# Criss-cross attention: projections, joint row and column softmax, residual add

A Trainium2 kernel in raw Bass, and a series of changes to it. Each change is traced through the code, then its result is given.

For each batch, the kernel splits chunks of `X` into high and low halves in `x_split`, projects keys, queries and values on the tensor engine, and computes row energies as it goes. It then reloads keys and queries as `KQ`, computes column energies in groups of four columns, and keeps unnormalised exponentials in `e_dram`. Maxima and sums of both directions are merged in `st` into two factors kept in `mx`. Two attention passes, columns then rows, load `Pe` and `V` in rings of three, scale, transpose, multiply, and add the result into `X`. The three buffer sets `x_split`/`v_out`, `KQ` and `V`/`Pe`/`Pt`/`st` share SBUF space, and every hand-over between engines is a counted semaphore, some of them raised by `START` in advance.

## The inputs

The reference program's inputs, by name, type and shape:

~~~text
x: float32 [8, 512, 96, 96]
L0_conv_Wq: float32 [64, 512]
L0_conv_bq: float32 [64]
L0_conv_Wk: float32 [64, 512]
L0_conv_bk: float32 [64]
L0_conv_Wv: float32 [512, 512]
L0_conv_bv: float32 [512]
L0_conv_gamma: float32 [1]
~~~

## The kernel

This version passes the check below.

~~~python
from contextlib import ExitStack
import concourse.bass as bass
from concourse import mybir
ALU = mybir.AluOpType
ACT = mybir.ActivationFunctionType
AX_X = mybir.AxisListType.X
F32 = mybir.dt.float32
F32R = mybir.dt.float32r
P = 128
N = 96
POS = N * N
ROWS = 4
CP = ROWS * N
CHUNKS = N // ROWS
PAIRS = CHUNKS // 2
TILES = CP // P
SUB = 2
SP_ = SUB * N
SUBS = N // SUB
ERING = 4
GROUP = 4
GROUPS = N // GROUP
RING = 3
TRIPLES = CHUNKS // RING
WIDE = 128
def criss_cross_attention(nc, x, wqk_t, wv_t, bqk, bv, gamma, out):
    B, C = x.shape[0], x.shape[1]
    CT = C // P
    CQ = wqk_t.shape[1] // 2
    assert x.shape[2] == N and x.shape[3] == N and C % P == 0 and 2 * CQ == P and CP % P == 0
    v_dram = nc.dram_tensor("v_scratch", (B, POS, C), F32, kind="Internal").ap()
    kq_dram = nc.dram_tensor("kq_scratch", (B, 2, CQ, POS), F32, kind="Internal").ap()
    e_dram = nc.dram_tensor("e_scratch", (2, B, N, N, N), F32, kind="Internal").ap()
    x_v = x.rearrange("b (t p) h w -> b p t (h w)", p=P)
    out_v = out.rearrange("b (t p) h w -> b p t (h w)", p=P)
    v_by_column = v_dram.rearrange("b (g w) c -> b g w c", g=N)
    v_by_row = v_dram.rearrange("b (h u) c -> b u h c", h=N)
    ctx = ExitStack()
    with ctx:
        def sb(name, shape, dt=F32, at=None):
            return (at or ctx).enter_context(nc.sbuf_tensor(name, shape, dt))
        def sem(name):
            return ctx.enter_context(nc.semaphore(name))
        X = sb("X", [P, CT, POS])
        Wv_hi = sb("Wv_hi", [P, CT, C], F32R)
        Wv_lo = sb("Wv_lo", [P, CT, C], F32R)
        Wqk_hi = sb("Wqk_hi", [P, CT, P], F32R)
        Wqk_lo = sb("Wqk_lo", [P, CT, P], F32R)
        bqk_sb = sb("bqk_sb", [P, 1])
        gamma_sb = sb("gamma_sb", [P, 1])
        kq = sb("kq", [P, 2, SP_])
        E = sb("E", [N, RING * GROUP, N])
        E_rows = E[:, 0:ERING * SUB, :].rearrange("p (e r) n -> p e r n", r=SUB)
        E_cols = E[:, :, :].rearrange("p (e r) n -> p e r n", r=GROUP)
        mx = sb("mx", [N, 2, N])
        zs = sb("zs", [N, 2, N])
        with ExitStack() as s1:
            x_split = sb("x_split", [P, 2, 2, CT, CP], F32R, s1)
            ident_ = sb("ident_", [N, N], F32, s1)
            gap = sb("gap", [P, POS - 4 * CT * CP - N - (TILES + 1) * C], F32, s1)
            v_out = sb("v_out", [P, TILES, C], F32, s1)
            bv_row = sb("bv_row", [P, C], F32, s1)
        with ExitStack() as s2:
            KQ = sb("KQ", [P, POS], F32, s2)
        with ExitStack() as s3:
            V = sb("V", [P, RING, ROWS, C], F32, s3)
            ident = sb("ident", [N, N], F32, s3)
            Pe = sb("Pe", [N, RING, ROWS, N], F32, s3)
            Pt = sb("Pt", [P, RING, CP + WIDE - N], F32, s3)
            st = sb("st", [N, 4, N], F32, s3)
        slot_rows = 2 * CT * CP // N
        ident_row = 2 * slot_rows
        gap_rows = (gap.shape[1]) // N
        bank = [ctx.enter_context(nc.psum_tensor(f"bank{i}", [P, 512], F32)) for i in range(8)]
        v_ps, kq_ps, e_ps = bank[0:2], bank[2:4], bank[4:6]
        ce_ps = bank[5:8]
        t_ps, f_ps, o_ps = bank[2:5], bank[5], bank[6:8] + bank[0:2]
        RAW_V, RAW_QK = slice(POS - CT * C, POS), slice(POS - CT * P, POS)
        consts_in = sem("consts_in")
        kq_padded = sem("kq_padded")
        w_hi_made = sem("w_hi_made")
        w_lo_made = sem("w_lo_made")
        x_in = [sem(f"x_in{j}") for j in range(2)]
        bv_in = sem("bv_in")
        x_hi_made = sem("x_hi_made")
        x_lo_made = sem("x_lo_made")
        v_summed = sem("v_summed")
        v_evicted = sem("v_evicted")
        v_stored = [sem(f"v_stored{j}") for j in range(TILES)]
        kq_summed = sem("kq_summed")
        kq_evicted = sem("kq_evicted")
        kq_stored = sem("kq_stored")
        sync_stages = sem("sync_stages")
        kq_in = sem("kq_in")
        e_summed = sem("e_summed")
        e_maxed = sem("e_maxed")
        e_shifted = sem("e_shifted")
        e_exped = sem("e_exped")
        e_stored = [sem(f"e_stored{j}") for j in range(ERING)]
        q_gathered = sem("q_gathered")
        c_summed = sem("c_summed")
        c_maxed = sem("c_maxed")
        c_shifted = sem("c_shifted")
        c_exped = sem("c_exped")
        pool_passed = sem("pool_passed")
        c_masked = sem("c_masked")
        c_stored = [sem(f"c_stored{j}") for j in range(RING)]
        z_summed = sem("z_summed")
        ident_made = sem("ident_made")
        st_turned = sem("st_turned")
        st_step = sem("st_step")
        st_exped = sem("st_exped")
        f_turned = sem("f_turned")
        f_made = sem("f_made")
        v_in = [sem(f"v_in{j}") for j in range(RING)]
        p_in = [sem(f"p_in{j}") for j in range(RING)]
        pt_padded = sem("pt_padded")
        v_padded = [sem(f"v_padded{j}") for j in range(RING)]
        p_scaled = sem("p_scaled")
        p_turned = sem("p_turned")
        pt_made = sem("pt_made")
        o_summed = sem("o_summed")
        o_added = sem("o_added")
        out_stored = [sem(f"out_stored{j}") for j in range(2)]
        def g_no(b, along, p, c):
            return b * (2 * CHUNKS) + CHUNKS * along + p * RING + c
        ST_STEPS = 8
        START = {x_in[0]: 16, x_in[1]: 16, kq_stored: 16, **{s: 16 for s in v_stored + e_stored + c_stored},
                 out_stored[0]: 16 * PAIRS, out_stored[1]: 16 * PAIRS,
                 kq_evicted: 3, v_evicted: 2, v_summed: TILES + 1, e_shifted: 2, c_shifted: 3, e_summed: 1,
                 c_summed: 2, pt_made: 3, p_turned: 3, o_summed: 2 * ROWS + 1, o_added: 4}
        def past(s, n):
            return n + START[s]
        block = ctx.enter_context(nc.Block())
        @block.sync
        def _(sp):
            for s in (*x_in, *v_stored, kq_stored, *e_stored, *c_stored, *out_stored):
                sp.sem_inc(s, START[s])
            sp.dma_start(X[:, 0, RAW_V].rearrange("p (t n) -> p t n", t=CT),
                         wv_t.rearrange("(t p) n -> p t n", p=P)).then_inc(consts_in, 16)
            sp.dma_start(X[:, 1, RAW_QK].rearrange("p (t n) -> p t n", t=CT),
                         wqk_t.rearrange("(t p) n -> p t n", p=P)).then_inc(consts_in, 16)
            sp.dma_start(bqk_sb[:, :], bqk).then_inc(consts_in, 16)
            sp.dma_start(gamma_sb[:, :], gamma.to_broadcast((P, 1))).then_inc(consts_in, 16)
            def load_x(b, p, c):
                j, n = c % 2, p + c // 2
                sp.wait_ge(x_in[j], past(x_in[j], 16 * (b * PAIRS + n)))
                sp.wait_ge(out_stored[j], past(out_stored[j], 16 * ((b - 1) * PAIRS + n + 1)))
                at = bass.ds((p * 2 + c) * CP, CP)
                sp.dma_start(X[:, :, at], x_v[b, :, :, at]).then_inc(x_in[j], 16)
            def store_v(b, p, c, s):
                sp.wait_ge(v_evicted, past(v_evicted, b * (TILES * CHUNKS) + p * (2 * TILES) + TILES * c + s + 1))
                sp.dma_start(v_dram[b, bass.ds(p * (2 * CP) + (TILES * c + s) * P, P), :], v_out[:, s, :])\
                    .then_inc(v_stored[s], 16)
            def store_kq(b, p, c, v):
                u = 2 * c + v
                sp.wait_ge(kq_evicted, past(kq_evicted, b * SUBS + p * 4 + u + 1))
                sp.dma_start(kq_dram[b, :, :, bass.ds((p * 4 + u) * SP_, SP_)].rearrange("t c n -> c t n"),
                             kq[0:CQ, :, :]).then_inc(kq_stored, 16)
            def store_e(b, p, c, v):
                u = 2 * c + v
                sp.wait_ge(e_exped, b * SUBS + p * 4 + u + 1)
                sp.dma_start(e_dram[1, b, :, bass.ds((p * 4 + u) * SUB, SUB), :], E_rows[:, u % ERING, :, :])\
                    .then_inc(e_stored[u % ERING], 16)
            def load_kq(b, first_row, rows):
                at = slice(first_row * N, (first_row + rows) * N)
                sp.dma_start(KQ[:, at], kq_dram[b, :, :, at].rearrange("t c n -> (t c) n")).then_inc(kq_in, 16)
            def store_c(b, p, c):
                sp.wait_ge(c_masked, b * GROUPS + p * RING + c + 1)
                sp.dma_start(e_dram[0, b, :, bass.ds((p * RING + c) * GROUP, GROUP), :], E_cols[:, c, :, :])\
                    .then_inc(c_stored[c], 16)
            def load_attention(b, along, p, c, free=False):
                g = g_no(b, along, p, c)
                at = bass.ds((p * RING + c) * ROWS, ROWS)
                if not free:
                    sp.wait_ge(p_turned, past(p_turned, g - 2))
                sp.dma_start(Pe[:, c, :, :], e_dram[along, b, :, at, :]).then_inc(p_in[c], 16)
                if not free:
                    sp.wait_ge(o_summed, past(o_summed, (g - 2) * ROWS))
                sp.dma_start(V[0:N, c, :, :], (v_by_row if along else v_by_column)[b, :, at, :])\
                    .then_inc(v_in[c], 16)
            def store_out(b, p, c):
                sp.wait_ge(o_added, past(o_added, (b * (2 * CHUNKS) + CHUNKS + p * 2 + c + 1) * ROWS))
                at = bass.ds((p * 2 + c) * CP, CP)
                sp.dma_start(out_v[b, :, :, at], X[:, :, at]).then_inc(out_stored[c % 2], 16)
            def next_x(b, p, c, drains):
                load_x(b, p, c)
                if drains:
                    store_out(b - 1, p, c + 2)
            def first_stage(b, drains):
                next_x(b, 0, 2, drains)
                sp.wait_ge(o_summed, past(o_summed, b * (2 * CHUNKS * ROWS)))
                sp.dma_start(bv_row[:, :], bv.to_broadcast((P, C))).then_inc(bv_in, 16)
                def stores(p, c, drains=False, x_too=True):
                    store_kq(b, p, c, 0)
                    if x_too:
                        next_x(b, p, c + 3, drains)
                    store_v(b, p, c, 0)
                    store_v(b, p, c, 1)
                    store_kq(b, p, c, 1)
                    store_e(b, p, c, 0)
                    store_v(b, p, c, 2)
                    store_e(b, p, c, 1)
                with sp.Fori(0, PAIRS - 3) as p:
                    for c in range(2):
                        stores(p, c, drains)
                for c in range(3):
                    stores(PAIRS - 3, c, drains and c == 0)
                for c in range(3, 5):
                    stores(PAIRS - 3, c, x_too=False)
                sp.wait_ge(v_summed, past(v_summed, (b + 1) * (TILES * CHUNKS) - TILES))
                sp.sem_inc(sync_stages, 1)
                load_kq(b, 0, slot_rows)
                store_kq(b, PAIRS - 1, 1, 0)
                store_v(b, PAIRS - 1, 1, 0)
                load_kq(b, ident_row + 1, gap_rows)
                store_v(b, PAIRS - 1, 1, 1)
                store_kq(b, PAIRS - 1, 1, 1)
                store_e(b, PAIRS - 1, 1, 0)
                store_v(b, PAIRS - 1, 1, 2)
                sp.wait_ge(v_summed, past(v_summed, (b + 1) * (TILES * CHUNKS)))
                sp.sem_inc(sync_stages, 1)
                load_kq(b, slot_rows, slot_rows)
                store_e(b, PAIRS - 1, 1, 1)
            def other_stages(b, last):
                for s in range(TILES):
                    sp.wait_ge(v_stored[s], past(v_stored[s], (b + 1) * (16 * CHUNKS)))
                sp.sem_inc(sync_stages, 1)
                sp.wait_ge(kq_stored, past(kq_stored, (b + 1) * (16 * SUBS)))
                load_kq(b, ident_row + 1 + gap_rows, N - ident_row - 1 - gap_rows)
                sp.wait_ge(st_turned, b + 1)
                load_kq(b, ident_row, 1)
                with sp.Fori(0, TRIPLES - 1) as p:
                    for c in range(RING):
                        store_c(b, p, c)
                store_c(b, TRIPLES - 1, 0)
                sp.wait_ge(c_summed, past(c_summed, (b + 1) * (2 * GROUPS)))
                sp.sem_inc(sync_stages, 1)
                load_attention(b, 0, 0, 0, free=True)
                store_c(b, TRIPLES - 1, 1)
                load_attention(b, 0, 0, 1, free=True)
                store_c(b, TRIPLES - 1, 2)
                load_attention(b, 0, 0, 2, free=True)
                for j in range(ERING):
                    sp.wait_ge(e_stored[j], past(e_stored[j], (b + 1) * (16 * SUBS // ERING)))
                sp.sem_inc(sync_stages, 1)
                for j in range(RING):
                    sp.wait_ge(c_stored[j], past(c_stored[j], (b + 1) * (16 * TRIPLES)))
                sp.sem_inc(sync_stages, 1)
                with sp.Fori(1, TRIPLES) as p:
                    for c in range(RING):
                        load_attention(b, 0, p, c)
                if last:
                    for c in range(RING):
                        load_attention(b, 1, 0, c)
                    with sp.Fori(0, CHUNKS // (2 * RING) - 1) as p:
                        for c in range(2 * RING):
                            load_attention(b, 1, p * 2 + 1 + c // RING, c % RING)
                            store_out(b, p * RING, c)
                    for c in range(RING):
                        load_attention(b, 1, TRIPLES - 1, c)
                        store_out(b, PAIRS - RING, c)
                    for c in range(RING):
                        store_out(b, PAIRS - RING, RING + c)
                else:
                    with sp.Fori(0, TRIPLES - 1) as p:
                        for c in range(RING):
                            load_attention(b, 1, p, c)
                    load_attention(b, 1, TRIPLES - 1, 0)
                    store_out(b, 0, 0)
                    load_attention(b, 1, TRIPLES - 1, 1)
                    store_out(b, 0, 1)
                    next_x(b + 1, 0, 0, True)
                    load_attention(b, 1, TRIPLES - 1, 2)
                    next_x(b + 1, 0, 1, True)
            for c in range(2):
                load_x(0, 0, c)
            sp.wait_ge(w_hi_made, 2)
            sp.wait_ge(w_lo_made, 2)
            first_stage(0, False)
            with sp.Fori(0, B - 1) as b:
                other_stages(b, False)
                first_stage(b + 1, True)
            other_stages(B - 1, True)
            for j in range(2):
                sp.wait_ge(out_stored[j], past(out_stored[j], 16 * PAIRS * B))
        @block.gpsimd
        def _(pool):
            def split_x(b, p, c):
                pool.wait_ge(x_hi_made, b * CHUNKS + p * 2 + c + 1)
                nc.gpsimd.tensor_tensor(x_split[:, c % 2, 1, :, :], X[:, :, bass.ds((p * 2 + c) * CP, CP)],
                                        x_split[:, c % 2, 0, :, :].bitcast(F32), ALU.subtract)\
                    .then_inc(x_lo_made, 1)
            def mask(b, p, c):
                pool.wait_ge(c_exped, b * GROUPS + p * RING + c + 1)
                pool.sem_inc(pool_passed, 1)
                nc.gpsimd.affine_select(out=E_cols[:, c, :, :], in_=E_cols[:, c, :, :], compare_op=ALU.not_equal,
                                        fill=0.0, base=0, pattern=[[0, GROUP], [-1, N]], channel_multiplier=1)\
                    .then_inc(c_masked, 1)
            def scale(b, along, p, c):
                pool.wait_ge(p_in[c], 16 * (b * (2 * TRIPLES) + along * TRIPLES + p + 1))
                f = mx[:, along, bass.ds((p * RING + c) * ROWS, ROWS)].unsqueeze(2).to_broadcast((N, ROWS, N))
                nc.gpsimd.tensor_tensor(Pe[:, c, :, :], Pe[:, c, :, :], f, ALU.mult)\
                    .then_inc(p_scaled, 1)
            def make_ident(times_before):
                nc.gpsimd.memset(ident[:, :], 0.0).then_inc(ident_made, 1)
                pool.wait_ge(ident_made, times_before * 2 + 1)
                pool.sem_inc(pool_passed, 1)
                nc.gpsimd.affine_select(out=ident[:, :], in_=ident[:, :], compare_op=ALU.not_equal, fill=1.0,
                                        base=0, pattern=[[-1, N]], channel_multiplier=1).then_inc(ident_made, 1)
            make_ident(0)
            with pool.Fori(0, B) as b:
                with pool.Fori(0, PAIRS) as p:
                    for c in range(2):
                        split_x(b, p, c)
                with pool.Fori(0, TRIPLES - 1) as p:
                    for c in range(RING):
                        mask(b, p, c)
                mask(b, TRIPLES - 1, 0)
                pool.wait_ge(c_summed, past(c_summed, (b + 1) * (2 * GROUPS)))
                pool.sem_inc(pool_passed, 1)
                make_ident(b + 1)
                mask(b, TRIPLES - 1, 1)
                nc.gpsimd.memset(Pt[0:N, :, CP:], 0.0).then_inc(pt_padded, 1)
                nc.gpsimd.memset(Pt[N:P, :, :], 0.0).then_inc(pt_padded, 1)
                mask(b, TRIPLES - 1, 2)
                nc.gpsimd.memset(V[N:P, 0, :, :], 0.0).then_inc(v_padded[0], 1)
                for along in range(2):
                    pool.wait_ge(f_made, b * 2 + along + 1)
                    pool.sem_inc(pool_passed, 1)
                    with pool.Fori(0, TRIPLES) as p:
                        for c in range(RING):
                            scale(b, along, p, c)
        @block.scalar
        def _(act):
            act.sem_inc(kq_evicted, START[kq_evicted])
            act.sem_inc(pt_made, START[pt_made])
            act.wait_ge(consts_in, 64)
            nc.scalar.activation(Wv_hi[:, :, :], X[:, 0, RAW_V].rearrange("p (t n) -> p t n", t=CT),
                                 ACT.Copy).then_inc(w_hi_made, 1)
            nc.scalar.activation(Wqk_hi[:, :, :], X[:, 1, RAW_QK].rearrange("p (t n) -> p t n", t=CT),
                                 ACT.Copy).then_inc(w_hi_made, 1)
            def round_x(b, p, c):
                j, n = c % 2, p + c // 2
                act.wait_ge(x_in[j], past(x_in[j], 16 * (b * PAIRS + n + 1)))
                act.wait_ge(v_summed, past(v_summed, (b * CHUNKS + p * 2 + c - 1) * TILES))
                nc.scalar.activation(x_split[:, j, 0, :, :], X[:, :, bass.ds((p * 2 + c) * CP, CP)], ACT.Copy)\
                    .then_inc(x_hi_made, 1)
            def evict_kq(b, p, c, v):
                u = 2 * c + v
                act.wait_ge(kq_summed, b * CHUNKS + p * 2 + c + 1)
                act.wait_ge(e_summed, past(e_summed, b * SUBS + p * 4 + u))
                act.wait_ge(kq_stored, past(kq_stored, 16 * (b * SUBS + p * 4 + u)))
                for i in range(2):
                    rows = slice(i * CQ, (i + 1) * CQ)
                    last = nc.scalar.activation(kq[0:CQ, i, :], kq_ps[c % 2][rows, v * SP_:(v + 1) * SP_],
                                                ACT.Identity, bias=bqk_sb[rows, :])
                last.then_inc(kq_evicted, 1)
            def exponentials(b, p, c):
                act.wait_ge(e_shifted, past(e_shifted, b * SUBS + p * 4 + c + 1))
                nc.scalar.activation(E_rows[:, c % ERING, :, :], E_rows[:, c % ERING, :, :], ACT.Exp)\
                    .then_inc(e_exped, 1)
            def gather_q(b, p, c, v):
                u = (p * RING + c) * 2 + v
                act.wait_ge(c_summed, past(c_summed, b * (2 * GROUPS) + u - 1))
                src = KQ[CQ:2 * CQ, :].rearrange("p (h w) -> p w h", w=N)[:, bass.ds(u * 2, 2), :]
                nc.scalar.activation(kq[0:CQ, v, :].rearrange("p (w h) -> p w h", w=2), src, ACT.Copy)\
                    .then_inc(q_gathered, 1)
            def exponentials_c(b, p, c):
                act.wait_ge(c_shifted, past(c_shifted, b * GROUPS + p * RING + c + 1))
                nc.scalar.activation(E_cols[:, c % RING, :, :], E_cols[:, c % RING, :, :], ACT.Exp)\
                    .then_inc(c_exped, 1)
            def copy_turned(b, along, p, c):
                g = g_no(b, along, p, c)
                act.wait_ge(p_turned, past(p_turned, g + 1))
                act.wait_ge(o_summed, past(o_summed, (g - 2) * ROWS))
                nc.scalar.activation(Pt[0:N, c, 0:CP], t_ps[c][0:N, 0:CP], ACT.Copy)\
                    .then_inc(pt_made, 1)
            with act.Fori(0, B) as b:
                act.wait_ge(o_summed, past(o_summed, b * (2 * CHUNKS * ROWS) - ROWS))
                round_x(b, 0, 0)
                def step(p, c, more):
                    evict_kq(b, p, c, 0)
                    if more:
                        round_x(b, p, c + 1)
                    evict_kq(b, p, c, 1)
                    exponentials(b, p, 2 * c)
                    exponentials(b, p, 2 * c + 1)
                with act.Fori(0, PAIRS - 1) as p:
                    for c in range(2):
                        step(p, c, True)
                for c in range(2):
                    step(PAIRS - 1, c, c == 0)
                act.wait_ge(kq_in, 16 * 5 * (b + 1))
                for c in range(RING):
                    for v in range(2):
                        gather_q(b, 0, c, v)
                with act.Fori(0, TRIPLES - 1) as p:
                    for c in range(RING, 2 * RING):
                        gather_q(b, p, c, 0)
                        exponentials_c(b, p, c - RING)
                        gather_q(b, p, c, 1)
                for c in range(RING):
                    exponentials_c(b, TRIPLES - 1, c)
                act.wait_ge(st_step, b * ST_STEPS + 3)
                nc.scalar.activation(st[:, 1:3, :], st[:, 1:3, :], ACT.Exp).then_inc(st_exped, 1)
                for j in (1, 2):
                    nc.scalar.activation(V[N:P, j, :, :].rearrange("p r c -> p (r c)"),
                                         kq[N:P, 0, 0:1].to_broadcast((P - N, ROWS * C)), ACT.Copy)\
                        .then_inc(v_padded[j], 1)
                for along in range(2):
                    with act.Fori(0, TRIPLES) as p:
                        for c in range(RING):
                            copy_turned(b, along, p, c)
        @block.vector
        def _(dve):
            dve.sem_inc(v_evicted, START[v_evicted])
            dve.sem_inc(e_shifted, START[e_shifted])
            dve.sem_inc(c_shifted, START[c_shifted])
            dve.sem_inc(o_added, START[o_added])
            nc.vector.memset(kq[CQ:P, :, :], 0.0).then_inc(kq_padded, 1)
            for hi, lo, slot, raw in ((Wv_hi, Wv_lo, 0, RAW_V), (Wqk_hi, Wqk_lo, 1, RAW_QK)):
                dve.wait_ge(w_hi_made, slot + 1)
                nc.vector.tensor_tensor(lo[:, :, :], X[:, slot, raw].rearrange("p (t n) -> p t n", t=CT),
                                        hi[:, :, :].bitcast(F32), ALU.subtract).then_inc(w_lo_made, 1)
            def evict_v(b, p, c, s):
                t = TILES * c + s
                dve.wait_ge(v_summed, past(v_summed, b * (TILES * CHUNKS) + p * (2 * TILES) + t + 1))
                dve.wait_ge(v_stored[s], past(v_stored[s], 16 * (b * CHUNKS + p * 2 + c)))
                nc.vector.tensor_tensor(v_out[:, s, :], v_ps[t % 2][:, :], bv_row[:, :], ALU.add)\
                    .then_inc(v_evicted, 1)
            def shift(b, p, c):
                e = b * SUBS + p * 4 + c
                ps = e_ps[c % 2][0:N, 0:SP_].rearrange("p (r n) -> p r n", r=SUB)
                m = mx[:, 1, bass.ds((p * 4 + c) * SUB, SUB)]
                dve.wait_ge(e_summed, past(e_summed, e + 1))
                nc.vector.tensor_reduce(m, ps, AX_X, ALU.max).then_inc(e_maxed, 1)
                dve.wait_ge(e_stored[c % ERING], past(e_stored[c % ERING], 16 * (b * (SUBS // ERING) + p + c // ERING)))
                dve.wait_ge(e_maxed, e + 1)
                nc.vector.tensor_tensor(E_rows[:, c % ERING, :, :], ps, m.unsqueeze(2).to_broadcast((N, SUB, N)),
                                        ALU.subtract).then_inc(e_shifted, 1)
            def sum_z(b, p, c):
                dve.wait_ge(e_exped, b * SUBS + p * 4 + c + 1)
                nc.vector.tensor_reduce(zs[:, 1, bass.ds((p * 4 + c) * SUB, SUB)], E_rows[:, c % ERING, :, :],
                                        AX_X, ALU.add).then_inc(z_summed, 1)
            def group_of(p, c):
                ps = ce_ps[c % RING][0:N, 0:GROUP * N].rearrange("p (r n) -> p r n", r=GROUP)
                return ps, mx[:, 0, bass.ds((p * RING + c) * GROUP, GROUP)]
            def max_c(b, p, c):
                ps, m = group_of(p, c)
                dve.wait_ge(c_summed, past(c_summed, 2 * (b * GROUPS + p * RING + c + 1)))
                nc.vector.tensor_reduce(m, ps, AX_X, ALU.max).then_inc(c_maxed, 1)
            def shift_c(b, p, c):
                ps, m = group_of(p, c)
                dve.wait_ge(c_stored[c % RING], past(c_stored[c % RING], 16 * (b * TRIPLES + p + c // RING)))
                dve.wait_ge(c_maxed, b * GROUPS + p * RING + c + 1)
                nc.vector.tensor_tensor(E_cols[:, c % RING, :, :], ps, m.unsqueeze(2).to_broadcast((N, GROUP, N)),
                                        ALU.subtract).then_inc(c_shifted, 1)
            def sum_c(b, p, c):
                dve.wait_ge(c_masked, b * GROUPS + p * RING + c + 1)
                nc.vector.tensor_reduce(zs[:, 0, bass.ds((p * RING + c) * GROUP, GROUP)], E_cols[:, c % RING, :, :],
                                        AX_X, ALU.add).then_inc(z_summed, 1)
            def add_attention(b, along, p, c):
                for r in range(ROWS):
                    n = g_no(b, along, p, c) * ROWS + r
                    dve.wait_ge(o_summed, past(o_summed, n + 1))
                    at = (p * RING + c) * ROWS + r
                    if along:
                        xs = X[:, :, bass.ds(at * N, N)]
                    else:
                        xs = X[:, :, :].rearrange("p t (h w) -> p t h w", w=N)[:, :, :, at]
                    nc.vector.tensor_tensor(xs, o_ps[r][:, :].rearrange("p (t n) -> p t n", t=CT)[:, :, 0:N], xs,
                                            ALU.add).then_inc(o_added, 1)
            with dve.Fori(0, B) as b:
                dve.wait_ge(bv_in, 16 * (b + 1))
                def step(p, c):
                    evict_v(b, p, c, 0)
                    evict_v(b, p, c, 1)
                    shift(b, p, 2 * c)
                    evict_v(b, p, c, 2)
                    sum_z(b, p, 2 * c)
                    shift(b, p, 2 * c + 1)
                    sum_z(b, p, 2 * c + 1)
                for c in range(2):
                    step(0, c)
                with dve.Fori(1, PAIRS) as p:
                    for c in range(2):
                        step(p, c)
                max_c(b, 0, 0)
                for j in range(ERING):
                    dve.wait_ge(e_stored[j], past(e_stored[j], 16 * (b + 1) * (SUBS // ERING)))
                for c in range(1, 4):
                    if c == 3:
                        sum_c(b, 0, 0)
                    max_c(b, 0, c)
                    shift_c(b, 0, c - 1)
                with dve.Fori(0, TRIPLES - 2) as p:
                    for c in range(4, 4 + RING):
                        sum_c(b, p, c - 3)
                        max_c(b, p, c)
                        shift_c(b, p, c - 1)
                for c in (4, 5):
                    sum_c(b, TRIPLES - 2, c - 3)
                    max_c(b, TRIPLES - 2, c)
                    shift_c(b, TRIPLES - 2, c - 1)
                sum_c(b, TRIPLES - 1, 0)
                shift_c(b, TRIPLES - 1, 2)
                turned = t_ps[0][0:N, 0:2 * N].rearrange("p (k n) -> p k n", k=2)
                steps = b * ST_STEPS
                dve.wait_ge(st_turned, b + 1)
                dve.wait_ge(c_maxed, (b + 1) * GROUPS)
                nc.vector.tensor_tensor(st[:, 0, :], turned[:, 0, :], mx[:, 0, :], ALU.max).then_inc(st_step, 1)
                dve.wait_ge(st_step, steps + 1)
                nc.vector.tensor_tensor(st[:, 1, :], mx[:, 0, :], st[:, 0, :], ALU.subtract).then_inc(st_step, 1)
                nc.vector.tensor_tensor(st[:, 2, :], turned[:, 0, :], st[:, 0, :], ALU.subtract).then_inc(st_step, 1)
                sum_c(b, TRIPLES - 1, 1)
                dve.wait_ge(st_exped, b + 1)
                nc.vector.tensor_tensor(st[:, 3, :], turned[:, 1, :], st[:, 2, :], ALU.mult).then_inc(st_step, 1)
                sum_c(b, TRIPLES - 1, 2)
                dve.wait_ge(z_summed, (b + 1) * (SUBS + GROUPS))
                nc.vector.tensor_tensor(st[:, 0, :], st[:, 1, :], zs[:, 0, :], ALU.mult).then_inc(st_step, 1)
                dve.wait_ge(st_step, steps + 5)
                nc.vector.tensor_tensor(st[:, 0, :], st[:, 0, :], st[:, 3, :], ALU.add).then_inc(st_step, 1)
                nc.vector.tensor_scalar(st[:, 1:3, :], st[:, 1:3, :], gamma_sb[0:N, 0:1], None, ALU.mult)\
                    .then_inc(st_step, 1)
                dve.wait_ge(st_step, steps + 7)
                nc.vector.reciprocal(st[:, 3, :], st[:, 0, :]).then_inc(st_step, 1)
                dve.wait_ge(st_step, steps + 8)
                nc.vector.tensor_tensor(mx[:, 0, :], st[:, 1, :], st[:, 3, :], ALU.mult).then_inc(f_made, 1)
                nc.vector.tensor_tensor(st[:, 0, :], st[:, 2, :], st[:, 3, :], ALU.mult).then_inc(f_turned, 1)
                dve.wait_ge(f_turned, b * 2 + 2)
                nc.vector.tensor_copy(mx[:, 1, :], f_ps[0:N, 0:N]).then_inc(f_made, 1)
                for along in range(2):
                    if along:
                        dve.wait_ge(o_added, past(o_added, (b * (2 * CHUNKS) + CHUNKS) * ROWS))
                        for c in range(RING):
                            add_attention(b, 1, 0, c)
                    with dve.Fori(along, TRIPLES) as p:
                        for c in range(RING):
                            add_attention(b, along, p, c)
        @block.tensor
        def _(pe):
            for s in (v_summed, e_summed, c_summed, p_turned, o_summed):
                pe.sem_inc(s, START[s])
            pe.wait_ge(kq_padded, 1)
            pe.wait_ge(w_hi_made, 2)
            pe.wait_ge(w_lo_made, 2)
            def project_v(b, p, c, s):
                j, t = c % 2, TILES * c + s
                pe.wait_ge(v_evicted, past(v_evicted, b * (TILES * CHUNKS) + p * (2 * TILES) + t - 1))
                at = slice(s * P, (s + 1) * P)
                for ct in range(CT):
                    for n, (lo, w) in enumerate(((0, Wv_hi), (0, Wv_lo), (1, Wv_hi))):
                        last = nc.tensor.matmul(v_ps[t % 2][:, :], x_split[:, j, lo, ct, at], w[:, ct, :],
                                                start=(ct == 0 and n == 0), stop=(ct == CT - 1 and n == 2))
                last.then_inc(v_summed, 1)
            def project_kq(b, p, c):
                j = c % 2
                pe.wait_ge(x_hi_made, b * CHUNKS + p * 2 + c + 1)
                pe.wait_ge(x_lo_made, b * CHUNKS + p * 2 + c + 1)
                pe.wait_ge(kq_evicted, past(kq_evicted, b * SUBS + p * 4 + 2 * (c - 1)))
                for ct in range(CT):
                    for n, (w, lo) in enumerate(((Wqk_hi, 0), (Wqk_hi, 1), (Wqk_lo, 0))):
                        last = nc.tensor.matmul(kq_ps[j][:, 0:CP], w[:, ct, :], x_split[:, j, lo, ct, :],
                                                start=(ct == 0 and n == 0), stop=(ct == CT - 1 and n == 2))
                last.then_inc(kq_summed, 1)
            def row_energies(b, p, c):
                pe.wait_ge(kq_evicted, past(kq_evicted, b * SUBS + p * 4 + c + 1))
                pe.wait_ge(e_shifted, past(e_shifted, b * SUBS + p * 4 + c - 1))
                for r in range(SUB):
                    at = slice(r * N, (r + 1) * N)
                    last = nc.tensor.matmul(e_ps[c % 2][0:N, at], kq[:, 1, at], kq[:, 0, at], start=True, stop=True)
                last.then_inc(e_summed, 1)
            def column_energies(b, p, c):
                pe.wait_ge(c_shifted, past(c_shifted, b * GROUPS + p * RING + c - 2))
                for v in range(2):
                    pe.wait_ge(q_gathered, 2 * (b * GROUPS + p * RING + c) + v + 1)
                    for r in range(2):
                        at = (2 * v + r) * N
                        k = KQ[:, :].rearrange("p (h w) -> p h w", w=N)[:, :, (p * RING + c) * GROUP + 2 * v + r]
                        last = nc.tensor.matmul(ce_ps[c][0:N, at:at + N], kq[:, v, r * N:(r + 1) * N], k,
                                                start=True, stop=True)
                    last.then_inc(c_summed, 1)
            def turn(b, along, p, c):
                g = g_no(b, along, p, c)
                pe.wait_ge(p_scaled, g + 1)
                pe.wait_ge(pt_made, past(pt_made, g - 2))
                for r in range(ROWS):
                    last = nc.tensor.transpose(t_ps[c][0:N, r * N:(r + 1) * N], Pe[:, c, r, :], ident[:, :])
                last.then_inc(p_turned, 1)
            def attend(b, along, p, c):
                g = g_no(b, along, p, c)
                pe.wait_ge(pt_made, past(pt_made, g + 1))
                pe.wait_ge(v_in[c], 16 * (b * (2 * TRIPLES) + along * TRIPLES + p + 1))
                for r in range(ROWS):
                    pe.wait_ge(o_added, past(o_added, g * ROWS + r - 3))
                    for ct in range(CT):
                        last = nc.tensor.matmul(o_ps[r][:, ct * WIDE:(ct + 1) * WIDE],
                                                V[:, c, r, ct * P:(ct + 1) * P], Pt[:, c, r * N:r * N + WIDE],
                                                start=True, stop=True)
                    last.then_inc(o_summed, 1)
            with pe.Fori(0, B) as b:
                def step(p, c, first=False):
                    project_kq(b, p, c)
                    if first:
                        pe.wait_ge(o_added, past(o_added, b * (2 * CHUNKS * ROWS)))
                    project_v(b, p, c, 0)
                    project_v(b, p, c, 1)
                    row_energies(b, p, 2 * c)
                    project_v(b, p, c, 2)
                    row_energies(b, p, 2 * c + 1)
                for c in range(2):
                    step(0, c, first=(c == 0))
                with pe.Fori(1, PAIRS) as p:
                    for c in range(2):
                        step(p, c)
                pe.wait_ge(ident_made, (b + 1) * 2)
                pe.wait_ge(z_summed, b * (SUBS + GROUPS) + SUBS)
                nc.tensor.transpose(t_ps[0][0:N, 0:N], mx[:, 1, :], ident[:, :])
                nc.tensor.transpose(t_ps[0][0:N, N:2 * N], zs[:, 1, :], ident[:, :]).then_inc(st_turned, 1)
                pe.wait_ge(e_shifted, past(e_shifted, (b + 1) * SUBS))
                for c in range(RING):
                    column_energies(b, 0, c)
                with pe.Fori(1, TRIPLES) as p:
                    for c in range(RING):
                        column_energies(b, p, c)
                pe.wait_ge(ident_made, (b + 2) * 2)
                pe.wait_ge(f_turned, b * 2 + 1)
                nc.tensor.transpose(f_ps[0:N, 0:N], st[:, 0, :], ident[:, :]).then_inc(f_turned, 1)
                for along in range(2):
                    if along == 0:
                        pe.wait_ge(pt_padded, (b + 1) * 2)
                        for j in range(RING):
                            pe.wait_ge(v_padded[j], b + 1)
                    turn(b, along, 0, 0)
                    with pe.Fori(0, TRIPLES - 1) as p:
                        for c in range(RING):
                            turn(b, along, p + (c + 1) // RING, (c + 1) % RING)
                            attend(b, along, p, c)
                    for c in range(RING):
                        if c < RING - 1:
                            turn(b, along, TRIPLES - 1, c + 1)
                        attend(b, along, TRIPLES - 1, c)
def kernel(**inputs):
    import numpy as np
    import concourse.bacc as bacc
    from concourse.bass_utils import run_bass_kernel_spmd
    w = {k: np.asarray(v) for k, v in inputs.items()}
    arrays = {
        "x": w["x"],
        "wqk_t": np.ascontiguousarray(np.concatenate([w["L0_conv_Wk"], w["L0_conv_Wq"]], 0).T),
        "wv_t": np.ascontiguousarray(w["L0_conv_Wv"].T),
        "bqk": np.concatenate([w["L0_conv_bk"], w["L0_conv_bq"]])[:, None],
        "bv": w["L0_conv_bv"][None, :],
        "gamma": w["L0_conv_gamma"][None, :],
    }
    nc = bacc.Bacc("TRN2", target_bir_lowering=False, num_devices=1)
    args = [nc.dram_tensor(f"in_{k}", a.shape, F32, kind="ExternalInput").ap() for k, a in arrays.items()]
    out = nc.dram_tensor("out", w["x"].shape, F32, kind="ExternalOutput").ap()
    criss_cross_attention(nc, *args, out)
    r = run_bass_kernel_spmd(nc, [{f"in_{k}": a for k, a in arrays.items()}], core_ids=[0])
    return r.results[0]["out"]
~~~

## The check

Each version is built for the chip and then run in the instruction-level simulator with its race detector on. The run must end, and the outputs must be finite and agree with the reference within bounds. A version can fail by a data race (a PSUM bank conflict among them), a semaphore race, a deadlock, NaN or inf, wrong values, a read of memory that it has not written, or a refusal by the build. The simulator fills memory that was never written with NaN and refuses most reads of bytes that still belong to an earlier tile.

## Change 1, to the kernel above

~~~diff
--- before.py
+++ after.py
@@ -169,14 +169,12 @@
                 sp.wait_ge(c_masked, b * GROUPS + p * RING + c + 1)
                 sp.dma_start(e_dram[0, b, :, bass.ds((p * RING + c) * GROUP, GROUP), :], E_cols[:, c, :, :])\
                     .then_inc(c_stored[c], 16)
-            def load_attention(b, along, p, c, free=False):
+            def load_attention(b, along, p, c):
                 g = g_no(b, along, p, c)
                 at = bass.ds((p * RING + c) * ROWS, ROWS)
-                if not free:
-                    sp.wait_ge(p_turned, past(p_turned, g - 2))
+                sp.wait_ge(p_turned, past(p_turned, g - 2))
                 sp.dma_start(Pe[:, c, :, :], e_dram[along, b, :, at, :]).then_inc(p_in[c], 16)
-                if not free:
-                    sp.wait_ge(o_summed, past(o_summed, (g - 2) * ROWS))
+                sp.wait_ge(o_summed, past(o_summed, (g - 2) * ROWS))
                 sp.dma_start(V[0:N, c, :, :], (v_by_row if along else v_by_column)[b, :, at, :])\
                     .then_inc(v_in[c], 16)
             def store_out(b, p, c):
@@ -191,10 +189,8 @@
                 next_x(b, 0, 2, drains)
                 sp.wait_ge(o_summed, past(o_summed, b * (2 * CHUNKS * ROWS)))
                 sp.dma_start(bv_row[:, :], bv.to_broadcast((P, C))).then_inc(bv_in, 16)
-                def stores(p, c, drains=False, x_too=True):
+                def stores(p, c):
                     store_kq(b, p, c, 0)
-                    if x_too:
-                        next_x(b, p, c + 3, drains)
                     store_v(b, p, c, 0)
                     store_v(b, p, c, 1)
                     store_kq(b, p, c, 1)
@@ -203,11 +199,12 @@
                     store_e(b, p, c, 1)
                 with sp.Fori(0, PAIRS - 3) as p:
                     for c in range(2):
-                        stores(p, c, drains)
-                for c in range(3):
-                    stores(PAIRS - 3, c, drains and c == 0)
-                for c in range(3, 5):
-                    stores(PAIRS - 3, c, x_too=False)
+                        next_x(b, p, c + 3, drains)
+                        stores(p, c)
+                for c in range(5):
+                    if c < 3:
+                        next_x(b, PAIRS - 3, c + 3, drains and c == 0)
+                    stores(PAIRS - 3, c)
                 sp.wait_ge(v_summed, past(v_summed, (b + 1) * (TILES * CHUNKS) - TILES))
                 sp.sem_inc(sync_stages, 1)
                 load_kq(b, 0, slot_rows)
@@ -236,11 +233,11 @@
                 store_c(b, TRIPLES - 1, 0)
                 sp.wait_ge(c_summed, past(c_summed, (b + 1) * (2 * GROUPS)))
                 sp.sem_inc(sync_stages, 1)
-                load_attention(b, 0, 0, 0, free=True)
+                load_attention(b, 0, 0, 0)
                 store_c(b, TRIPLES - 1, 1)
-                load_attention(b, 0, 0, 1, free=True)
+                load_attention(b, 0, 0, 1)
                 store_c(b, TRIPLES - 1, 2)
-                load_attention(b, 0, 0, 2, free=True)
+                load_attention(b, 0, 0, 2)
                 for j in range(ERING):
                     sp.wait_ge(e_stored[j], past(e_stored[j], (b + 1) * (16 * SUBS // ERING)))
                 sp.sem_inc(sync_stages, 1)
@@ -327,7 +324,6 @@
                 nc.gpsimd.memset(V[N:P, 0, :, :], 0.0).then_inc(v_padded[0], 1)
                 for along in range(2):
                     pool.wait_ge(f_made, b * 2 + along + 1)
-                    pool.sem_inc(pool_passed, 1)
                     with pool.Fori(0, TRIPLES) as p:
                         for c in range(RING):
                             scale(b, along, p, c)
@@ -395,13 +391,15 @@
                 for c in range(RING):
                     for v in range(2):
                         gather_q(b, 0, c, v)
+                    if c == RING - 1:
+                        exponentials_c(b, 0, 0)
                 with act.Fori(0, TRIPLES - 1) as p:
                     for c in range(RING, 2 * RING):
                         gather_q(b, p, c, 0)
-                        exponentials_c(b, p, c - RING)
+                        exponentials_c(b, p, c - 2)
                         gather_q(b, p, c, 1)
-                for c in range(RING):
-                    exponentials_c(b, TRIPLES - 1, c)
+                exponentials_c(b, TRIPLES - 1, 1)
+                exponentials_c(b, TRIPLES - 1, 2)
                 act.wait_ge(st_step, b * ST_STEPS + 3)
                 nc.scalar.activation(st[:, 1:3, :], st[:, 1:3, :], ACT.Exp).then_inc(st_exped, 1)
                 for j in (1, 2):
~~~

The change makes every `load_attention` call wait, moves `next_x` ahead of `stores`, drops the `pool_passed` increment before the `scale` loops, and issues each `exponentials_c` one group earlier. Two things are to be checked: whether each `exponentials_c` can get its `c_shifted` count from gathers already issued, and whether `scale` still reads `mx` only after `f_made` without the `pool_passed` increment.

Write g for `p * RING + c`. A loop pass issues `gather_q` for the first half of g, `exponentials_c` for g - 2, then the second half's gather. On the vector engine, `shift_c` of g - 2 follows `sum_c` of g - 4 and `max_c` of g - 1. Both gathers of g - 1 were issued one pass earlier, and its `column_energies` needs shifts only through g - 4. `sum_c` of g - 4 needs an exponential issued two calls earlier. Group 0 has six gathers before it and needs only groups 0 and 1. The calls take groups 0, 1 to 21, 22 and 23 once each, and every `c_shifted` count is reachable.

`pool.wait_ge(f_made, b * 2 + along + 1)` still precedes each `scale` loop. The product into `mx[:, 0, :]` gives the first `f_made` increment and the copy into `mx[:, 1, :]` the second, so each pass reads a finished half.

The first three `load_attention` calls now wait only for the previous batch's turns and attends. `next_x` waits on `x_in`, `out_stored` and the previous batch's `o_added`, independent of `store_kq`.

Verdict: it passes the check.

Result: the version passed the check.

## Change 2, to the kernel above

~~~diff
--- before.py
+++ after.py
@@ -627,12 +627,11 @@
                 pe.wait_ge(ident_made, (b + 2) * 2)
                 pe.wait_ge(f_turned, b * 2 + 1)
                 nc.tensor.transpose(f_ps[0:N, 0:N], st[:, 0, :], ident[:, :]).then_inc(f_turned, 1)
+                pe.wait_ge(pt_padded, (b + 1) * 2)
+                for j in range(RING):
+                    pe.wait_ge(v_padded[j], b + 1)
+                turn(b, 0, 0, 0)
                 for along in range(2):
-                    if along == 0:
-                        pe.wait_ge(pt_padded, (b + 1) * 2)
-                        for j in range(RING):
-                            pe.wait_ge(v_padded[j], b + 1)
-                    turn(b, along, 0, 0)
                     with pe.Fori(0, TRIPLES - 1) as p:
                         for c in range(RING):
                             turn(b, along, p + (c + 1) // RING, (c + 1) % RING)
@@ -640,6 +639,8 @@
                     for c in range(RING):
                         if c < RING - 1:
                             turn(b, along, TRIPLES - 1, c + 1)
+                        elif along == 0:
+                            turn(b, 1, 0, 0)
                         attend(b, along, TRIPLES - 1, c)
 def kernel(**inputs):
     import numpy as np
~~~

The change issues the first `turn` of the second attention pass before the last `attend` of the first pass, and takes the padding waits and the first `turn` out of the `along` loop. Two things are to be checked: whether the `p_scaled` count for `turn(b, 1, 0, 0)` can be reached without that last `attend`, and whether `t_ps[0]` has been copied out before this `turn` writes it.

For `turn(b, 1, 0, 0)`, g is 48b + 24, so `p_scaled` must reach 48b + 25. The `scale` behind it waits for `f_made` at 2b + 2, given before the first pass's adds, and for the load into `Pe[:, 0, :, :]`. That load waits for 48b + 22 turns, which means groups 0 to 21 of this pass. In `load_attention` the `Pe` transfer is issued before the `o_summed` wait for `V`. The last `attend` is group 23, and the count is reached without it.

`pe.wait_ge(pt_made, past(pt_made, g - 2))` asks for 48b + 22 copies. Group 21 was the last to use `t_ps[0]`, and its `copy_turned` is the 22nd of the batch, so the bank has been read when the new `turn` writes it.

Each pass still has 24 turns: one first turn, 21 in the loop and two in the tail. With `along` equal to 1 and `c` equal to 2 neither branch runs. The padding waits still precede every `attend` of the batch.

Verdict: it passes the check.

Result: the version passed the check.

## Change 3, on top of change 1

~~~diff
--- before.py
+++ after.py
@@ -124,7 +124,7 @@
         out_stored = [sem(f"out_stored{j}") for j in range(2)]
         def g_no(b, along, p, c):
             return b * (2 * CHUNKS) + CHUNKS * along + p * RING + c
-        ST_STEPS = 8
+        ST_STEPS = 7
         START = {x_in[0]: 16, x_in[1]: 16, kq_stored: 16, **{s: 16 for s in v_stored + e_stored + c_stored},
                  out_stored[0]: 16 * PAIRS, out_stored[1]: 16 * PAIRS,
                  kq_evicted: 3, v_evicted: 2, v_summed: TILES + 1, e_shifted: 2, c_shifted: 3, e_summed: 1,
@@ -324,6 +324,7 @@
                 nc.gpsimd.memset(V[N:P, 0, :, :], 0.0).then_inc(v_padded[0], 1)
                 for along in range(2):
                     pool.wait_ge(f_made, b * 2 + along + 1)
+                    pool.sem_inc(pool_passed, 1)
                     with pool.Fori(0, TRIPLES) as p:
                         for c in range(RING):
                             scale(b, along, p, c)
~~~

The change sets `ST_STEPS` to 7 and puts back the `pool_passed` increment after the wait on `f_made`. Two things are to be checked: whether `ST_STEPS` equals the number of `st_step` increments per batch, so that the vector engine's waits hold in every batch, and whether the scalar engine's wait for `st_step` covers both writes to `st[:, 1:3, :]` before its exponential.

Eight lines of a batch carry `.then_inc(st_step, 1)`: the maximum, two subtractions, the products into `st[:, 3, :]` and `st[:, 0, :]`, the addition, the `tensor_scalar` and the `reciprocal`. For `b` equal to 1, `steps = b * ST_STEPS` is now 7, while batch 0 has already left `st_step` at 8. `dve.wait_ge(st_step, steps + 1)` asks for 8 and passes before the maximum of batch 1 completes. The next line subtracts `st[:, 0, :]`, which that maximum writes. The Trainium skill (VectorE: DVE Perf Modes) states that the drain between two vector instructions does not make a read after a write safe, so this read of `st` races.

The scalar engine waits for `b * ST_STEPS + 3`, which is 10. The maximum brings the count to 9 and the first subtraction to 10, so the exponential of `st[:, 1:3, :]` can start before `st[:, 2, :]` is written. This second fault is met later, since count 10 comes from the subtraction that has already read `st[:, 0, :]` unordered.

Verdict: it fails with a data race.

Result: the version failed with a data race.

~~~text
RaceCondition: Single-core race (core 0)
READ(st) without proper synchronization with prior op WRITE(st) which is DVE instruction #781, but this READ is only synchronized with DVE instructions through #777.
Prior Instruction I-3362 : DVE TensorTensor wait:S[c_maxed]>=R[DVE_tmp_3359] out=[dt.float32@st_set:[[384, 96], [1, 96]]] in=[dt.float32@bank2_set:[[512, 96], [1, 96]], dt.float32@mx_set:[[192, 96], [1, 96]]] op=AluOpType.max  update:S[st_step]++1
Current Instruction I-3368 : DVE TensorTensor wait:S[st_step]>=R[DVE_tmp_3365] out=[dt.float32@st_set+96:[[384, 96], [1, 96]]] in=[dt.float32@mx_set:[[192, 96], [1, 96]], dt.float32@st_set:[[384, 96], [1, 96]]] op=AluOpType.subtract  update:S[st_step]++1
~~~

## Change 4, to the kernel above

~~~diff
--- before.py
+++ after.py
@@ -379,6 +379,8 @@
             with act.Fori(0, B) as b:
                 act.wait_ge(o_summed, past(o_summed, b * (2 * CHUNKS * ROWS) - ROWS))
                 round_x(b, 0, 0)
+                act.wait_ge(o_summed, past(o_summed, b * (2 * CHUNKS * ROWS)))
+                round_x(b, 0, 1)
                 def step(p, c, more):
                     evict_kq(b, p, c, 0)
                     if more:
@@ -386,7 +388,9 @@
                     evict_kq(b, p, c, 1)
                     exponentials(b, p, 2 * c)
                     exponentials(b, p, 2 * c + 1)
-                with act.Fori(0, PAIRS - 1) as p:
+                step(0, 0, False)
+                step(0, 1, True)
+                with act.Fori(1, PAIRS - 1) as p:
                     for c in range(2):
                         step(p, c, True)
                 for c in range(2):
~~~

The change rounds the second chunk of each batch right after the first, behind a new wait on `o_summed`, and peels the first two calls of the scalar engine's `step` out of its loop. Two things are to be checked: whether slot 1 of `x_split` is free of reads of the overlapping `V` when it is written, and whether `round_x` still runs once per chunk, in order.

Slot 1 of `x_split` takes elements 3072 to 6143 of the shared space, which hold the second half of `V` slot 1 and all of `V` slot 2. Their last reader in a batch is the `attend` of the 48th group, whose fourth row brings `o_summed` to 192(b + 1) above its start. The new wait before `round_x(b, 0, 1)` asks for `b * (2 * CHUNKS * ROWS)`, all 192 rows of each earlier batch, so those reads are complete. The low half of the slot is written by `split_x`, which waits for `x_hi_made` and so follows. Those attends depend on scalar copies issued before this wait, and chunk 1 of `X` is loaded before `first_stage`, so the wait can be met.

`round_x` takes chunks 0 and 1 first. `step(0, 0, False)` rounds none, and `step(0, 1, True)` rounds chunk 2. The loop from 1 to 10 rounds chunks 3 to 22, and `step(PAIRS - 1, 0, True)` rounds chunk 23. That makes 24 increments of `x_hi_made` per batch, in chunk order, as `project_kq` and `split_x` count them.

Verdict: it passes the check.

Result: the version passed the check.

## Change 5, on top of change 1

This one passes the check and is taken as given; a later change starts from it.

~~~diff
--- before.py
+++ after.py
@@ -324,6 +324,7 @@
                 nc.gpsimd.memset(V[N:P, 0, :, :], 0.0).then_inc(v_padded[0], 1)
                 for along in range(2):
                     pool.wait_ge(f_made, b * 2 + along + 1)
+                    pool.sem_inc(pool_passed, 1)
                     with pool.Fori(0, TRIPLES) as p:
                         for c in range(RING):
                             scale(b, along, p, c)
~~~

## Change 6, on top of change 4

~~~diff
--- before.py
+++ after.py
@@ -76,7 +76,9 @@
         ce_ps = bank[5:8]
         t_ps, f_ps, o_ps = bank[2:5], bank[5], bank[6:8] + bank[0:2]
         RAW_V, RAW_QK = slice(POS - CT * C, POS), slice(POS - CT * P, POS)
-        consts_in = sem("consts_in")
+        wqk_in = sem("wqk_in")
+        wv_in = sem("wv_in")
+        small_in = sem("small_in")
         kq_padded = sem("kq_padded")
         w_hi_made = sem("w_hi_made")
         w_lo_made = sem("w_lo_made")
@@ -136,12 +138,6 @@
         def _(sp):
             for s in (*x_in, *v_stored, kq_stored, *e_stored, *c_stored, *out_stored):
                 sp.sem_inc(s, START[s])
-            sp.dma_start(X[:, 0, RAW_V].rearrange("p (t n) -> p t n", t=CT),
-                         wv_t.rearrange("(t p) n -> p t n", p=P)).then_inc(consts_in, 16)
-            sp.dma_start(X[:, 1, RAW_QK].rearrange("p (t n) -> p t n", t=CT),
-                         wqk_t.rearrange("(t p) n -> p t n", p=P)).then_inc(consts_in, 16)
-            sp.dma_start(bqk_sb[:, :], bqk).then_inc(consts_in, 16)
-            sp.dma_start(gamma_sb[:, :], gamma.to_broadcast((P, 1))).then_inc(consts_in, 16)
             def load_x(b, p, c):
                 j, n = c % 2, p + c // 2
                 sp.wait_ge(x_in[j], past(x_in[j], 16 * (b * PAIRS + n)))
@@ -263,18 +259,24 @@
                     for c in range(RING):
                         store_out(b, PAIRS - RING, RING + c)
                 else:
-                    with sp.Fori(0, TRIPLES - 1) as p:
+                    with sp.Fori(0, TRIPLES - 3) as p:
                         for c in range(RING):
                             load_attention(b, 1, p, c)
-                    load_attention(b, 1, TRIPLES - 1, 0)
-                    store_out(b, 0, 0)
-                    load_attention(b, 1, TRIPLES - 1, 1)
-                    store_out(b, 0, 1)
-                    next_x(b + 1, 0, 0, True)
-                    load_attention(b, 1, TRIPLES - 1, 2)
-                    next_x(b + 1, 0, 1, True)
-            for c in range(2):
-                load_x(0, 0, c)
+                    leaves, comes = (0, 2, 5, 8), (4, 7)
+                    for n in range(3 * RING):
+                        load_attention(b, 1, TRIPLES - 3 + n // RING, n % RING)
+                        if n in leaves:
+                            store_out(b, 0, leaves.index(n))
+                        if n in comes:
+                            load_x(b + 1, 0, comes.index(n))
+            load_x(0, 0, 0)
+            sp.dma_start(X[:, 1, RAW_QK].rearrange("p (t n) -> p t n", t=CT),
+                         wqk_t.rearrange("(t p) n -> p t n", p=P)).then_inc(wqk_in, 16)
+            sp.dma_start(X[:, 0, RAW_V].rearrange("p (t n) -> p t n", t=CT),
+                         wv_t.rearrange("(t p) n -> p t n", p=P)).then_inc(wv_in, 16)
+            sp.dma_start(bqk_sb[:, :], bqk).then_inc(small_in, 16)
+            sp.dma_start(gamma_sb[:, :], gamma.to_broadcast((P, 1))).then_inc(small_in, 16)
+            load_x(0, 0, 1)
             sp.wait_ge(w_hi_made, 2)
             sp.wait_ge(w_lo_made, 2)
             first_stage(0, False)
@@ -335,11 +337,6 @@
         def _(act):
             act.sem_inc(kq_evicted, START[kq_evicted])
             act.sem_inc(pt_made, START[pt_made])
-            act.wait_ge(consts_in, 64)
-            nc.scalar.activation(Wv_hi[:, :, :], X[:, 0, RAW_V].rearrange("p (t n) -> p t n", t=CT),
-                                 ACT.Copy).then_inc(w_hi_made, 1)
-            nc.scalar.activation(Wqk_hi[:, :, :], X[:, 1, RAW_QK].rearrange("p (t n) -> p t n", t=CT),
-                                 ACT.Copy).then_inc(w_hi_made, 1)
             def round_x(b, p, c):
                 j, n = c % 2, p + c // 2
                 act.wait_ge(x_in[j], past(x_in[j], 16 * (b * PAIRS + n + 1)))
@@ -376,6 +373,10 @@
                 act.wait_ge(o_summed, past(o_summed, (g - 2) * ROWS))
                 nc.scalar.activation(Pt[0:N, c, 0:CP], t_ps[c][0:N, 0:CP], ACT.Copy)\
                     .then_inc(pt_made, 1)
+            act.wait_ge(wqk_in, 16)
+            nc.scalar.activation(Wqk_hi[:, :, :], X[:, 1, RAW_QK].rearrange("p (t n) -> p t n", t=CT),
+                                 ACT.Copy).then_inc(w_hi_made, 1)
+            act.wait_ge(small_in, 32)
             with act.Fori(0, B) as b:
                 act.wait_ge(o_summed, past(o_summed, b * (2 * CHUNKS * ROWS) - ROWS))
                 round_x(b, 0, 0)
@@ -423,10 +424,15 @@
             dve.sem_inc(c_shifted, START[c_shifted])
             dve.sem_inc(o_added, START[o_added])
             nc.vector.memset(kq[CQ:P, :, :], 0.0).then_inc(kq_padded, 1)
-            for hi, lo, slot, raw in ((Wv_hi, Wv_lo, 0, RAW_V), (Wqk_hi, Wqk_lo, 1, RAW_QK)):
-                dve.wait_ge(w_hi_made, slot + 1)
-                nc.vector.tensor_tensor(lo[:, :, :], X[:, slot, raw].rearrange("p (t n) -> p t n", t=CT),
-                                        hi[:, :, :].bitcast(F32), ALU.subtract).then_inc(w_lo_made, 1)
+            dve.wait_ge(w_hi_made, 1)
+            nc.vector.tensor_tensor(Wqk_lo[:, :, :], X[:, 1, RAW_QK].rearrange("p (t n) -> p t n", t=CT),
+                                    Wqk_hi[:, :, :].bitcast(F32), ALU.subtract).then_inc(w_lo_made, 1)
+            dve.wait_ge(wv_in, 16)
+            nc.vector.tensor_copy(Wv_hi[:, :, :], X[:, 0, RAW_V].rearrange("p (t n) -> p t n", t=CT))\
+                .then_inc(w_hi_made, 1)
+            dve.wait_ge(w_hi_made, 2)
+            nc.vector.tensor_tensor(Wv_lo[:, :, :], X[:, 0, RAW_V].rearrange("p (t n) -> p t n", t=CT),
+                                    Wv_hi[:, :, :].bitcast(F32), ALU.subtract).then_inc(w_lo_made, 1)
             def evict_v(b, p, c, s):
                 t = TILES * c + s
                 dve.wait_ge(v_summed, past(v_summed, b * (TILES * CHUNKS) + p * (2 * TILES) + t + 1))
@@ -547,8 +553,7 @@
             for s in (v_summed, e_summed, c_summed, p_turned, o_summed):
                 pe.sem_inc(s, START[s])
             pe.wait_ge(kq_padded, 1)
-            pe.wait_ge(w_hi_made, 2)
-            pe.wait_ge(w_lo_made, 2)
+            pe.wait_ge(w_lo_made, 1)
             def project_v(b, p, c, s):
                 j, t = c % 2, TILES * c + s
                 pe.wait_ge(v_evicted, past(v_evicted, b * (TILES * CHUNKS) + p * (2 * TILES) + t - 1))
@@ -607,6 +612,7 @@
                 def step(p, c, first=False):
                     project_kq(b, p, c)
                     if first:
+                        pe.wait_ge(w_lo_made, 2)
                         pe.wait_ge(o_added, past(o_added, b * (2 * CHUNKS * ROWS)))
                     project_v(b, p, c, 0)
                     project_v(b, p, c, 1)
~~~

The change splits `consts_in` into three semaphores, reorders the initial loads, makes `Wv_hi` on the vector engine, and spreads the first stores and next loads of `X` over the last nine `load_attention` calls. Two things are to be checked: whether each `load_x` overwrites a chunk only after its `store_out` has landed, and whether each weight matmul follows the making of its `hi` and `lo` halves.

`leaves, comes = (0, 2, 5, 8), (4, 7)` stores chunk 0 at n = 0 and chunk 1 at n = 2, then loads chunk 0 at n = 4 and chunk 1 at n = 7. The load of chunk 0 waits until `out_stored[0]` is 16(12b + 1) above its start. The next store on that semaphore, chunk 2, is issued at n = 5. For `out_stored[1]`, chunk 3 is stored at n = 8, after the load of chunk 1. The Trainium skill (DMA: Bandwidth & Descriptors) warns that a later transfer can fill an earlier one's count; here none is in flight, so each count shows its chunk landed.

`Wqk_hi` brings `w_hi_made` to 1, and the vector engine then writes `Wqk_lo`. Its `tensor_copy` into `Wv_hi` makes 2, it waits for 2, and `Wv_lo` brings `w_lo_made` to 2. The tensor engine waits for 1 before `project_kq` and for 2 before the first `project_v`, so both halves exist each time.

`act.wait_ge(small_in, 32)` covers `bqk_sb` and `gamma_sb`; the vector engine reads `gamma_sb` after `st_exped`.

Verdict: it passes the check.

Result: the version passed the check.

## Change 7, on top of change 5

~~~diff
--- before.py
+++ after.py
@@ -392,8 +392,6 @@
                 for c in range(RING):
                     for v in range(2):
                         gather_q(b, 0, c, v)
-                    if c == RING - 1:
-                        exponentials_c(b, 0, 0)
                 with act.Fori(0, TRIPLES - 1) as p:
                     for c in range(RING, 2 * RING):
                         gather_q(b, p, c, 0)
~~~

The change removes the call `exponentials_c(b, 0, 0)` that followed the first three groups of `gather_q`, and leaves the loop and the two calls after it as they were. Two things are to be checked: whether every column group is still exponentiated once per batch before `mask` works on it, and whether `c_exped` still reaches the count that each `mask` waits for.

The loop makes 7 × 3 calls of `exponentials_c`, for groups 1 to 21, and the two calls after it take groups 22 and 23. Group 0 has no call left. `mask(b, 0, 0)` waits for one `c_exped` increment, which group 1 now supplies, so group 0 would be masked and stored as shifted energies. That is wrong data, but values are compared only if the run ends.

In batch 0, `c_exped` stops at 23, and `mask(b, TRIPLES - 1, 2)` waits for 24. Pool holds there with `c_masked` at 23. The vector engine holds in `sum_c(b, TRIPLES - 1, 2)`, which waits for 24, ahead of the product that first raises `f_turned`. The tensor engine waits for `f_turned` at 1 before its first `turn`. The scalar engine, past its 23 exponentials, holds in `copy_turned` for `p_turned` at 4, where `START` left 3 and the next increment comes from that `turn`. Its next `exponentials_c` belongs to the next batch, behind this copy. Pool waits on scalar, scalar on tensor, tensor on vector, and vector on Pool.

Verdict: it deadlocks.

Result: the version deadlocked.

~~~text
DeadlockException: Deadlock detected!
simulate(): machine quiescent with 8 timeline(s) still parked — deadlock:
  Core 0: PE waits for DVE, DVE waits for PL, PL waits for ACT, ACT waits for PE.
  The program has branches, so an instruction said to be still to come may never run.
  Core 0: PE is stuck at I-4322 (Matmult, kernel.py:626): f_turned (Sem142) is 0 and must be >= 1. DVE I-3385 (TensorTensor, kernel.py:527) would add 1, but comes 9 instructions after I-3369, where DVE is stuck; 1 more instruction would add to it.
  Core 0: DVE is stuck at I-3369 (TensorReduce, kernel.py:458): c_masked (Sem133) is 23 and must be >= 24. PL I-2223 (TensorScalarAffineSelect, kernel.py:294) adds 1 on each pass of its loop, and PL is stuck in that loop at I-2271; 5 more instructions would add to it.
[cut]
~~~
